# A change to a kernel

A Trainium2 kernel in raw Bass. Each change is traced through the code before it is run; then its result is given, and at the end why.

## The inputs

From the reference program:

~~~python
kernel_name = 'mk_xattn_ffn_d4_seqx_r8_df6a52'
~~~

The reference program's inputs, by name, type and shape:

~~~text
x: float32 [8, 56, 256]
ctx_2048: float32 [8, 1500, 256]
itok_BxS_0_1023: int32 [8, 56]
mask_BxS2_bk0: bool [8, 1500]
mask_BxS2_ff1: float32 [8, 1500]
L0_xattn_W_kvc: float32 [256, 64]
L0_xattn_W_dq: float32 [256, 96]
L0_xattn_W_uq: float32 [96, 2048]
L0_xattn_W_qr: float32 [96, 1024]
L0_xattn_W_uk: float32 [64, 2048]
L0_xattn_W_kr: float32 [64, 64]
L0_xattn_W_uv: float32 [64, 2048]
L0_xattn_W_o: float32 [2048, 256]
L0_ffn_W1: float32 [1024, 256]
L0_ffn_W2: float32 [256, 1024]
L1_ffn_gate_w: float32 [16, 256]
L1_ffn_expert_gate_up: float32 [16, 352, 256]
L1_ffn_expert_down: float32 [16, 256, 176]
L1_ffn_shared_gate_up: float32 [1408, 256]
L1_ffn_shared_down: float32 [256, 704]
L1_ffn_shared_gate_vec: float32 [1, 256]
L2_xattn_Wq: float32 [256, 256]
L2_xattn_bq: float32 [256]
L2_xattn_Wk: float32 [256, 256]
L2_xattn_bk: float32 [256]
L2_xattn_Wv: float32 [256, 256]
L2_xattn_bv: float32 [256]
L2_xattn_Wqf: float32 [64, 16]
L2_xattn_Wkf: float32 [64, 16]
L2_xattn_Wo: float32 [256, 256]
L2_xattn_bo: float32 [256]
L2_ffn_w_gate: float32 [704, 256]
L2_ffn_w_up: float32 [704, 256]
L2_ffn_w_down: float32 [256, 704]
L2_ffn_up_reorder_index: int32 [256]
L2_ffn_down_reorder_index: int32 [704]
L3_xattn_Wq: float32 [256, 2048]
L3_xattn_Wk: float32 [256, 2048]
L3_xattn_Wv: float32 [256, 2048]
L3_xattn_Wo: float32 [2048, 256]
L3_ffn_gate_w: float32 [256, 8]
L3_ffn_w_gate_up: float32 [8, 256, 1024]
L3_ffn_w_down: float32 [8, 512, 256]
L3_ffn_shared_gate_up: float32 [256, 1024]
L3_ffn_shared_down: float32 [512, 256]
~~~

## The kernel

This version passes the check below. Parts that the changes do not touch are left out, as marked.

~~~python
from contextlib import ExitStack
import numpy as np
import concourse.bass as bass
from concourse import mybir
F32 = mybir.dt.float32
BF16 = mybir.dt.bfloat16
I32 = mybir.dt.int32
U32 = mybir.dt.uint32
U8 = mybir.dt.uint8
ACT = mybir.ActivationFunctionType
ALU = mybir.AluOpType
AXIS = mybir.AxisListType
REDUCE = bass.bass_isa.ReduceOp
P = 128
B, S, D = 8, 56, 256
SP = 64
PAIRS = B // 2
T = B * SP
TOK = B * S
DC = D // P
# ... lines 21 to 52 left out
class Core:
    def __init__(self, nc, ctx, dram):
# ... lines 55 to 60 left out
        self.ident = sb("ident", [P, P])
# ... lines 62 to 69 left out
        self.psum = ctx.enter_context(nc.psum_tensor("psum", [P, 8, 512], F32))
# ... lines 71 to 119 left out
    def first_context_hi(self, act):
        act.sem_inc(self.t_hi_ready, AHEAD)
        act.wait_ge(self.memory_t_in[0], DMA)
        for c in range(DC):
            act.copy(self.t_parts[0][:, c, :], self.ctx_t[:, 0, c, :]).then_inc(self.t_hi_ready, 1)
        act.wait_ge(self.memory_w_in, 5 * DMA)
        for full, hi, _lo in self.memory_w_splits():
            act.copy(hi, full).then_inc(self.memory_w_hi, 1)
# ... lines 128 to 150 left out
    def new_norm(self, turned=True):
        k = self.norms
        self.norms += 1
        if turned:
# ... lines 155 to 158 left out
    def row_stats(self, dve, link, a):
# ... lines 160 to 165 left out
        dve.tensor_scalar(self.var_eps[:, 2 * a:2 * a + 2], self.mean_var[:, 2 * a:2 * a + 2, 1], EPS, None,
                          ALU.add).then_inc(self.ln_stats, 1)
# ... lines 168 to 178 left out
    def keep_busy(self, pe, n, bank=5):
        for _ in range(n):
            pe.matmul(self.psum[:, bank, :], self.idle[:, 0:P], self.idle[:, :], start=True, stop=True)
    def ln_tensor(self, pe, k):
        for i in range(PAIRS):
            pe.wait_ge(self.ln_rows, PAIRS * k + i + 1)
            for c in range(DC):
                ins = pe.transpose(self.psum[:, i // 2, (2 * c + i % 2) * P:(2 * c + i % 2 + 1) * P],
                                   self.xn_rows[:, i, c * P:(c + 1) * P], self.ident[:, :])
            if i % 2:
                ins.then_inc(self.ln_turned, 1)
    def ln_scalar(self, act, k, cols=None):
        for a in range(2):
            act.wait_ge(self.ln_turned, 2 * self.turn_of[k] + a + 1)
            act.copy((self.xn_cols if cols is None else cols)[:, :, 2 * a * P:(2 * a + 2) * P],
# ... lines 194 to 218 left out
H, HD = 16, 128
KVC, QC, R = 64, 96, 64
WIN = 9
GQ = 14
GROUPS = S // GQ
GR = GQ * WIN
HH = H // 2
ROW0 = GQ * HH
def window_attention(core):
    nc, dram, ps = core.nc, core.dram, core.psum
    k_ln = core.new_norm()
    dve0, Z = core.dve_n, AHEAD
    scale = 1.0 / float(np.sqrt(np.float32(HD + R)))
    ctx = ExitStack()
    with ctx:
# ... lines 234 to 245 left out
        w_o = sb("w_o", [P, H, D])
        w_vo = sb("w_vo", [P, HH, D])
# ... lines 248 to 270 left out
        vals = sb("vals", [GR, 2, GROUPS, KVC])
# ... lines 272 to 277 left out
        lat = sb("lat", [P, HH, T])
# ... lines 279 to 311 left out
        lat_ready = sem("w_lat_ready")
        out_mm = sem("w_out_mm")
# ... lines 314 to 320 left out
        def _(sp):
            sp.dma_start(core.ident[:, :], dram["c_ident"]).then_inc(core.const_ready, DMA)
# ... lines 323 to 332 left out
            for dst, src in ((w_uv_t, "w_uv_t"), (w_o, "w_o")):
                sp.dma_start(dst[:, :, :], dram[src]).then_inc(out_in, DMA)
        @block.gpsimd
        def _(pool):
# ... lines 337 to 349 left out
            pool.wait_ge(q_rot, 2 * HH)
            pool.wait_ge(q_abs, 1 + 2 * HH)
# ... lines 352 to 359 left out
        def _(pe):
# ... lines 361 to 384 left out
            for j in range(HH):
# ... lines 386 to 388 left out
                bank = 3 * (j % 2)
                pe.matmul(packed(ps[:, bank, 0:TOK]), w_abs[:, j * P:(j + 1) * P], lq, start=True, stop=True)
                for k in range(2):
                    ins = pe.matmul(packed(ps[:, bank + 1 + k, 0:TOK]), w_qr[:, k, j * P:(j + 1) * P], lq,
                                    start=True, stop=True)
                ins.then_inc(q_mm, 1)
            def value_output(a):
                if a:
                    pe.wait_ge(comp_ready, 4)
                for j in range(4 * a, 4 * a + 4):
                    for k in range(2):
                        ins = pe.matmul(ps[k * KVC:(k + 1) * KVC, 6 + j // 2 % 2, (j % 2) * D:(j % 2 + 1) * D],
                                        w_uv_t[:, j + k * HH, :], w_o[:, j + k * HH, :], start=True, stop=True)
                ins.then_inc(comp_mm, 1)
            def turn_rows(b):
# ... lines 404 to 408 left out
                for c, done in ((2, 0), (0, 1), (1, 2)):
                    if done and b >= 3:
                        pe.wait_ge(prob_t_ready, Z + 2 * (b - 3) + done)
                    for g in range(GROUPS):
                        ins = pe.transpose(ps[:, c, g * GR:(g + 1) * GR], got[:, b % 2, g, c * P:(c + 1) * P],
                                           core.ident[0:GR, 0:GR])
# ... lines 415 to 426 left out
            def turn_keys(b):
                if b >= B:
                    return
                for g in range(GROUPS):
                    ins = pe.transpose(ps[0:GR, 2, g * P:(g + 1) * P], keys[:, b % 2, g * GR:(g + 1) * GR],
                                       core.ident[:, :])
                ins.then_inc(val_mm, 1)
            def score(b):
# ... lines 435 to 439 left out
                for k in range(2):
                    for g in range(GROUPS):
                        ins = pe.matmul(ps[0:ROW0, 5 + k, g * GR:(g + 1) * GR],
                                        q_now[:, b % 2, g, k * HH:(k + 1) * HH, :].rearrange("p h q -> p (h q)"),
                                        keys[:, b % 2, g * GR:(g + 1) * GR], start=True, stop=True)
                ins.then_inc(score_mm, 1)
            def turn_probs(b):
                pe.wait_ge(normed, Z + b + 1)
                for k in range(2):
                    for g in range(GROUPS):
                        ins = pe.transpose(ps[0:GR, k, g * ROW0:(g + 1) * ROW0], prob[:, k, g * GR:(g + 1) * GR],
                                           core.ident[0:ROW0, 0:ROW0])
                    ins.then_inc(prob_turned, 1)
            def mix(b):
                pe.wait_ge(val_ready, Z + b + 1)
                pe.wait_ge(lat_ready, Z + b)
                pe.wait_ge(prob_t_ready, Z + 2 * b + 2)
                for g in range(GROUPS):
                    at = slice(g * ROW0, (g + 1) * ROW0)
                    for k in range(2):
# ... lines 460 to 471 stand in the diff
            pe.wait_ge(q_rot, 2 * HH)
            pe.wait_ge(q_abs, 1 + 2 * HH)
            turn_rows(0)
            project(0)
            value_output(1)
            turn_rows(1)
            pe.wait_ge(comp_ready, 5)
            score(0)
            project(1)
            turn_keys(0)
            turn_rows(2)
            for b in range(B):
# ... lines 484 to 495 stand in the diff
        def _(act):
            load_rows(act, 0)
            for dst, src in ((w_uq_t, "w_uq_t"), (w_uk_t, "w_uk_t")):
                act.dma_start(dst[:, :, :], dram[src]).then_inc(absorb_in, DMA)
            for x in (got_t_ready, key_latent, val_ready, exped, prob_t_ready):
                act.sem_inc(x, Z)
            core.ln_scalar(act, k_ln)
            act.wait_ge(comp_mm, 1)
            act.copy(w_abs[:, :], ps[0:QC, 3:5, :].rearrange("p a n -> p (a n)")).then_inc(comp_ready, 1)
            act.wait_ge(q_mm, 1)
            act.copy(q_lat[:, :], ps[0:QC, 7, :]).then_inc(q_abs, 1)
            act.wait_ge(comp_mm, 2)
            act.copy(w_key[:, :, KVC:P], ps[:, 6, 0:2 * P].rearrange("p (c k) -> p c k", c=2)[:, :, 0:R]) \
                .then_inc(comp_ready, 1)
            act.copy(w_key_sw[:, :, :], ps[:, 6, 0:2 * P].rearrange("p (c k) -> p c k", c=2)[:, :, R:P]) \
                .then_inc(comp_ready, 1)
            for j in range(HH):
                act.wait_ge(q_mm, 2 + j)
                for k in range(2):
                    act.copy(q_cat[0:KVC, :, 2 * j + k, :],
                             ps[k * KVC:(k + 1) * KVC, 3 * (j % 2), 0:TOK]
                             .rearrange("p (n q) -> p n q", q=GQ)).then_inc(q_abs, 1)
            def value_output(a):
                act.wait_ge(comp_mm, 3 + a)
                act.copy(w_vo[:, 4 * a:4 * a + 4, :].rearrange("p j n -> p (j n)"),
                         ps[:, 6:8, :].rearrange("p a n -> p (a n)")).then_inc(comp_ready, 1)
            def turned_rows(b):
# ... lines 523 to 526 left out
                for c in range(2):
                    act.copy(got_t[:, c, :], ps[:, c, 0:gt]).then_inc(got_t_ready, 1)
            def latent_keys(b):
# ... lines 530 to 533 left out
                act.copy(keys[0:KVC, b % 2, :], ps[0:KVC, 3, 0:gt]).then_inc(key_latent, 1)
            def values(b):
# ... lines 536 to 539 left out
                act.copy(vals[:, b % 2, :, :],
# ... lines 541 to 551 left out
            def turned_probs(b):
                for k in range(2):
                    act.wait_ge(prob_turned, Z + 2 * b + k + 1)
                    act.wait_ge(lat_mm, Z + b)
                    act.copy(prob_t[:, k, :], ps[0:GR, k, 0:GROUPS * ROW0]).then_inc(prob_t_ready, 1)
# ... lines 557 to 571 left out
        def _(dve):
            link = InOrder(dve, core.dve_step, dve0)
            for x in (key_ready, score_sb, maxed, normed, lat_ready):
# ... lines 575 to 585 left out
            link(dve.tensor_scalar(row_f[:, :], seg_k[:, :], win_k[:, 0:1], 0.0, ALU.add, ALU.max))
            link(dve.tensor_scalar(row_c[:, :], row_f[:, :], float(LK - 1), None, ALU.min))
            dve.tensor_tensor(rows_at[:, :], row_c[:, :], seq_row[:, :], ALU.add).then_inc(rows_known, 1)
            n_g = B * GROUPS
            link(dve.tensor_tensor(kid[:, :, :], seg_r[:, :].unsqueeze(2).to_broadcast([ROW0, n_g, WIN]),
                                   win_r[:, :].unsqueeze(1).to_broadcast([ROW0, n_g, WIN]), ALU.add))
# ... lines 592 to 594 left out
            link(dve.tensor_tensor(mask[:, :, :].rearrange("p n (q w) -> p n q w", w=WIN),
                                   diag[:, :].rearrange("p (q w) -> p q w", w=WIN).unsqueeze(1)
                                   .to_broadcast([ROW0, n_g, GQ, WIN]),
                                   outside[:, :, :].unsqueeze(2).to_broadcast([ROW0, n_g, GQ, WIN]), ALU.add))
            dve.wait_ge(query_in, DMA * 2)
            for j in range(HH):
                bank = 3 * (j % 2)
                dve.wait_ge(q_mm, 2 + j)
                link(dve.tensor_tensor(packed(rope_a[:, :]), packed(ps[:, bank + 1, 0:TOK]),
                                       rope_q[:, 0:1, :].to_broadcast([P, B, S]), ALU.mult))
                link(dve.tensor_tensor(packed(rope_b[:, :]), packed(ps[:, bank + 2, 0:TOK]),
                                       rope_q[:, 1:2, :].to_broadcast([P, B, S]), ALU.mult))
                for k in range(2):
                    r = slice(k * R, (k + 1) * R)
                    dve.tensor_tensor(q_cat[KVC:P, :, 2 * j + k, :],
                                      rope_a[r, :].rearrange("p (n q) -> p n q", q=GQ),
                                      rope_b[r, :].rearrange("p (n q) -> p n q", q=GQ), ALU.add) \
# ... lines 612 to 619 left out
            def rotary_keys(b):
# ... lines 621 to 628 left out
                dve.tensor_tensor(keys[KVC:P, b % 2, :], keys[KVC:P, b % 2, :], key_sin[KVC:P, :], ALU.add) \
                    .then_inc(key_ready, 1)
            def scored(b):
# ... lines 632 to 636 left out
                dve.scalar_tensor_tensor(scores[:, b % 2, :, :], ps[0:ROW0, 5:7, 0:gt], scale,
                                         mask[:, b * GROUPS:(b + 1) * GROUPS, :].rearrange("p g r -> p (g r)")
                                         .unsqueeze(1).to_broadcast([ROW0, 2, gt]),
                                         ALU.mult, ALU.add).then_inc(score_sb, 1)
# ... lines 641 to 650 left out
            def mixed(b):
                dve.wait_ge(lat_mm, Z + b + 1)
                dst = lat[:, :, b * SP:b * SP + S].rearrange("p j (g q) -> p g j q", g=GROUPS)
                dve.tensor_copy(dst, ps[:, 7, 0:GROUPS * ROW0].rearrange("p (g j q) -> p g j q", g=GROUPS, q=GQ)) \
                    .then_inc(lat_ready, 1)
# ... lines 656 to 667 left out
            for a in range(2):
                dve.wait_ge(out_mm, a + 1)
                link(dve.tensor_tensor(core.x_rows[:, 2 * a:2 * a + 2, :].rearrange("p i d -> p (i d)"),
                                       core.x_rows[:, 2 * a:2 * a + 2, :].rearrange("p i d -> p (i d)"),
                                       ps[:, 3 + a, :], ALU.add))
# ... lines 673 to 675 left out
        core.freed = (out_mm, 2)
FF0 = 1024
FT0 = FF0 // P
# ... lines 679 to 681 left out
def lookup_ffn(core):
    nc, dram, ps = core.nc, core.dram, core.psum
# ... lines 684 to 686 left out
    with ctx:
# ... lines 688 to 690 left out
        w2 = sb("f_w2", [P, FT0, D])
        tenths = sb("f_tenths", [P, 2, TOK])
        act_t = sb("f_act_t", [P, FT0, T])
        sem = core.sem
        w1_in, w2_in, up_mm, rounded, acted, out_mm = (sem("f_" + n) for n in
                                               ("w1_in", "w2_in", "up_mm", "rounded", "acted", "out_mm"))
# ... lines 697 to 707 left out
        def _(pe):
            core.ln_tensor(pe, k_ln)
            pe.wait_ge(core.ln_cols, core.cols_ready(k_ln))
            pe.wait_ge(w1_in, DMA)
            for f in range(FT0):
                if f >= 4:
                    pe.wait_ge(rounded, f - 3)
                for c in range(DC):
# ... lines 716 to 725 stand in the diff
                if i % 2:
                    ins.then_inc(out_mm, 1)
        @block.scalar
        def _(act):
            core.ln_scalar(act, k_ln)
            for f in range(FT0):
                act.wait_ge(rounded, f + 1)
                act.activation(unpad(act_t[:, f, :]), packed(tenths[:, f % 2, :]), ACT.Gelu_apprx_tanh,
                               scale=STEP).then_inc(acted, 1)
            core.first_context_hi(act)
        @block.vector
        def _(dve):
            link = InOrder(dve, core.dve_step, dve0)
            link(dve.memset(act_t[:, :, :], 0.0))
            for f in range(FT0):
                dve.wait_ge(up_mm, f + 1)
                if f >= 2:
                    dve.wait_ge(acted, f - 1)
                t = tenths[:, f % 2, :]
                link(dve.tensor_scalar(t, ps[:, 2 + f % 4, 0:TOK], 1.0 / STEP, QMIN, ALU.mult, ALU.max))
                link(dve.tensor_scalar(t, t, QMAX, ROUND, ALU.min, ALU.add))
                dve.tensor_scalar(t, t, ROUND, None, ALU.subtract).then_inc(rounded, 1)
            core.first_context_lo(dve)
            for a in range(2):
                dve.wait_ge(out_mm, a + 1)
                rows = core.x_rows[:, 2 * a:2 * a + 2, :].rearrange("p i d -> p (i d)")
                link(dve.tensor_tensor(rows, rows, ps[:, (7, 0)[a], :], ALU.add))
# ... lines 753 to 755 left out
        core.freed = (out_mm, 2)
NH2, HD2, FD2 = 16, 16, 64
HP = NH2 // 2
# ... lines 759 to 764 left out
FG = 512
# ... lines 766 to 770 left out
def memory_attention_and_features(core):
    nc, dram, ps = core.nc, core.dram, core.psum
    k_ln = core.new_norm()
    dve0, pool0, Z = core.dve_n, core.pool_n, AHEAD
    fp8 = core.fp8_weights
    ctx = ExitStack()
    with ctx:
# ... lines 778 to 802 left out
        v_now = sb("v_now", [KP, 2, 2, HP, VW])
# ... lines 804 to 806 left out
        names = ("r_in", "mask_in", "scored", "q_staged",
                 "score_mm", "maxed", "mask_read", "exped", "turned", "turned_sb", "out_mm", "added",
                 "kt_mm", "k_hi_ready", "k_lo_ready", "v_mm", "v_sb",
                 "feat_mm", "feat_act", "key_summed", "sum_mm", "sum_sb", "sum_turned", "sum_kept")
        (r_in, mask_in, scored, q_staged,
         score_mm, maxed, mask_read, exped, turned, turned_sb, out_mm, added,
# ... lines 813 to 822 left out
        def _(sp):
# ... lines 824 to 830 left out
            with sp.Fori(1, PAIRS) as n:
# ... lines 832 to 840 left out
                sp.wait_ge(out_mm, Z + n)
# ... lines 842 to 858 left out
        def _(pe):
            for s in (score_mm, turned, out_mm, kt_mm, v_mm, feat_mm, sum_mm, sum_turned):
# ... lines 861 to 877 left out
            def turn_probs(n):
                pe.wait_ge(exped, Z + n + 1)
                pe.wait_ge(feat_act, Z + 2 * KT * (2 * n + 1) - 4)
                for u in range(3):
                    if u == 2:
                        pe.wait_ge(turned_sb, Z + 3 * n + 1)
                    for x in range(4):
                        t = 4 * u + x
                        ins = pe.transpose(ps[0:KP, u % 2, x * P:(x + 1) * P], prob[:, t * KP:(t + 1) * KP],
                                           core.ident[:, :])
                    ins.then_inc(turned, 1)
            def mix(n):
                pe.wait_ge(turned_sb, Z + 3 * n + 3)
# ... lines 891 to 895 left out
                ins.then_inc(out_mm, 1)
# ... lines 897 to 945 left out
            def add_sums(b, u):
# ... lines 947 to 950 left out
                for x in range(2):
                    for p in range(HP):
# ... lines 953 to 957 left out
            def key_sums(b):
                pe.wait_ge(key_summed, Z + KT * (b + 1))
                for p in range(HP):
# ... lines 961 to 966 left out
            def turn_sums(b):
                pe.wait_ge(sum_sb, Z + b + 1)
                for q in range(HP // 2):
                    ins = pe.transpose(ps[:, 3, q * P:(q + 1) * P], sums_sb[:, q * P:(q + 1) * P],
                                       core.ident[:, :])
# ... lines 972 to 996 left out
        def _(act):
            for s in (exped, turned_sb, k_hi_ready, v_sb, feat_act, sum_sb):
                act.sem_inc(s, Z)
            def split_context(b, n, k):
                act.wait_ge(v_mm, Z + ROUNDS * b)
                act.wait_ge(t_in[k], DMA * (n + 1))
                for c in range(DC):
                    act.copy(t_hi[:, c, :], ctx_t[:, k, c, :]).then_inc(t_hi_ready, 1)
# ... lines 1005 to 1013 left out
            def rounds(b):
                for u in range(ROUNDS):
# ... lines 1016 to 1023 left out
                    for x in range(2):
                        act.wait_ge(feat_mm, Z + KT * b + 2 * u + x + 1)
                        for h in range(2):
                            act.activation(feat[:, u % 2, x, h, :], ps[0:KP, bank_of(u, 2 * x + h), :], ACT.Relu) \
# ... lines 1028 to 1030 left out
            def turned_probs(n):
                for u in range(3):
                    act.wait_ge(turned, Z + 3 * n + u + 1)
                    act.copy(prob_t[:, 4 * u:4 * u + 4, :].rearrange("p t q -> p (t q)"),
                             ps[0:KP, u % 2, :]).then_inc(turned_sb, 1)
            def keep_sums(b):
                act.wait_ge(sum_mm, Z + (ROUNDS + 1) * (b + 1))
                act.wait_ge(sum_turned, Z + b)
                act.copy(sums_sb[:, :], ps[:, 7, :]).then_inc(sum_sb, 1)
# ... lines 1040 to 1052 left out
        def _(dve):
# ... lines 1054 to 1061 left out
            def mask_scores(n):
# ... lines 1063 to 1069 left out
                dve.wait_ge(turned, Z + 3 * n)
                dve.scalar_tensor_tensor(prob[:, :].rearrange("p (m n) -> p m n", m=3), ps[:, 0:3, 0:KN],
                                         1.0 / 16.0, mask_add.rearrange("p (m n) -> p m n", m=3),
                                         ALU.mult, ALU.add).then_inc(scored, 1)
# ... lines 1074 to 1076 left out
            def add_out(n):
# ... lines 1078 to 1080 left out
                dve.wait_ge(out_mm, Z + n + 1)
                row = core.x_rows[:, n, :]
                dve.scalar_tensor_tensor(row, ps[:, 2, 0:D], inv[:, 0:1], row,
                                         ALU.mult, ALU.add).then_inc(added, 1)
# ... lines 1085 to 1112 left out
            def sequence(b, each_tile=None):
                dve.wait_ge(key_summed, Z + KT * b)
                link(dve.tensor_copy(mask_now[:, :], mask2[:, b, :]))
                for e in range(6):
                    dve.wait_ge(k_hi_ready, Z + 6 * b + e + 1)
                    at = slice((e % 3) * KN, (e % 3 + 1) * KN)
                    dve.scalar_tensor_tensor(k_lo[:, e // 3, at], ps[:, 4 + e % 3, 0:KN],
                                             b_k[:, e // 3:e // 3 + 1], k_hi[:, e // 3, at].bitcast(F32),
                                             ALU.add, ALU.subtract).then_inc(k_lo_ready, 1)
# ... lines 1122 to 1125 left out
                for u in range(ROUNDS):
# ... lines 1127 to 1132 left out
                    for x in range(2):
# ... lines 1134 to 1139 left out
                        else:
                            dve.wait_ge(key_summed, Z + KT * b + t + x)
                            dve.scalar_tensor_tensor(feat_sum[:, :, :], feat[:, u % 2, x, :, :],
                                                     mask_now[:, t + x:t + x + 1], feat_sum[:, :, :],
                                                     ALU.mult, ALU.add).then_inc(key_summed, 1)
# ... lines 1145 to 1151 left out
                    split_context(b + 1, (b + 1) % 2)
                if not second:
                    add_out(n)
                elif n + 1 < PAIRS:
                    mask_scores(n + 1)
            for a in range(2):
                core.norm_rows(dve, k_ln + 1, a)
            keep_kv(B - 1)
            core.dve_n = link.n
        core.freed = (sum_turned, Z + B)
def linear_attention(core):
    nc, dram, ps = core.nc, core.dram, core.psum
    k_ln = core.new_norm()
    dve0 = core.dve_n
    ctx = ExitStack()
    with ctx:
        def sb(name, shape, dt=F32):
            return ctx.enter_context(nc.sbuf_tensor("l_" + name, shape, dt))
        w_q = sb("w_q", [P, DC, D])
        w_o = sb("w_o", [P, DC, D])
        w_qf = sb("w_qf", [P, FG])
# ... lines 1173 to 1175 left out
        q_t = sb("q_t", [P, 2, T])
        feat_t = sb("feat_t", [P, HP, T])
        den = sb("den", [P, PAIRS, NH2])
        vals = sb("vals", [P, PAIRS, D])
        bias = sb("bias", [P, PAIRS, D])
        vals_t = sb("vals_t", [P, DC, T])
        sem = core.sem
        wq_in, w_in, q_mm, q_sb, feat_mm, feat_even, feat_odd, att_mm, divided, turned, turned_sb, out_mm = (sem("l_" + n) for n in (
            "wq_in", "weights_in", "q_mm", "q_sb", "feat_mm", "feat_even", "feat_odd", "att_mm", "divided", "turned", "turned_sb",
            "out_mm"))
        loads = ((w_qf[:, :], "l_w_qf"), (w_o[:, :, :], "l_w_o"))
# ... lines 1187 to 1202 left out
        def _(pe):
            pe.wait_ge(core.retired, 1)
            core.keep_busy(pe, 11)
# ... lines 1206 to 1209 left out
                for c in range(DC):
                    ins = pe.matmul(ps[:, 2 + g, :], w_q[:, c, g * P:(g + 1) * P], core.xn_cols[:, c, :],
                                    start=(c == 0), stop=(c == DC - 1))
                ins.then_inc(q_mm, 1)
            pe.wait_ge(w_in, n_in)
            for p in range(HP):
                if p % 4 == 0:
                    pe.wait_ge(q_sb, p // 4 + 1)
# ... lines 1218 to 1246 stand in the diff
            act.wait_ge(core.retired, 1)
            core.ln_scalar(act, k_ln)
            act.wait_ge(wq_in, 2 * DMA)
            for g in range(2):
                act.wait_ge(q_mm, g + 1)
                act.activation(q_t[:, g, :], ps[:, 2 + g, :], ACT.Identity, bias=b_q[:, g:g + 1]) \
                    .then_inc(q_sb, 1)
# ... lines 1254 to 1262 stand in the diff
            link = InOrder(dve, core.dve_step, dve0)
            dve.wait_ge(w_in, n_in)
            for p in range(1, HP, 2):
                dve.wait_ge(feat_mm, p + 1)
                dve.tensor_scalar(feat_t[:, p, :], ps[:, (4 + p) % 8, :], 0.0, None, ALU.max).then_inc(feat_odd, 1)
            for i in range(PAIRS):
                dve.wait_ge(att_mm, i + 1)
                got = ps[:, i, 0:HP * BW].rearrange("p (h w) -> p h w", w=BW)
                row = vals[:, i, :].rearrange("p (h e) -> p h e", e=HD2)
                bias_row = bias[:, i, :].rearrange("p (h e) -> p h e", e=HD2)
                each = den[:, i, :].rearrange("p (h k) -> p h k", k=2)
                link(dve.tensor_copy(each, got[:, :, 2 * HD2:BW]))
                link(dve.tensor_tensor(bias_row, b_v[:, :].rearrange("p (h e) -> p h e", e=HD2),
                                       den[:, i, :].unsqueeze(2).to_broadcast([P, NH2, HD2]), ALU.mult))
                link(dve.tensor_tensor(vals[:, i, :].rearrange("p (h e) -> p h e", h=HP),
                                       bias[:, i, :].rearrange("p (h e) -> p h e", h=HP),
                                       got[:, :, 0:2 * HD2], ALU.add))
                link(dve.tensor_scalar(den[:, i, :], den[:, i, :], 1e-8, None, ALU.add))
                link(dve.reciprocal(den[:, i, :], den[:, i, :]))
                dve.tensor_tensor(row, row, den[:, i, :].unsqueeze(2).to_broadcast([P, NH2, HD2]),
                                  ALU.mult).then_inc(divided, 1)
            for i in range(PAIRS):
                link(dve.tensor_tensor(core.x_rows[:, i, :], core.x_rows[:, i, :], b_o[:, :], ALU.add))
# ... lines 1286 to 1292 stand in the diff
                    link(dve.tensor_reduce(core.row_peak[:, 0:2], core.xn_rows[:, 0:2, :], AXIS.X, ALU.max,
                                           apply_absolute_value=True))
                core.norm_rows(dve, k_ln + 1, a)
            core.dve_n = link.n
        core.freed = (out_mm, 2)
FF2 = 704
FT2 = -(-FF2 // P)
# ... lines 1300 to 1308 left out
class Fp8Weights:
    def __init__(self, core, ctx):
        def sb(name, shape, dt=F32):
            return ctx.enter_context(core.nc.sbuf_tensor("q_" + name, shape, dt))
        self.core = core
        self.order = sb("order", [P, FT2], I32)
        self.rows = sb("w_rows", [P, 2, FT2, D])
# ... lines 1316 to 1322 left out
        core = self.core
        sp.dma_start(self.order[:, :], core.dram["q_order"]).then_inc(core.fp8_order_in, DMA)
        sp.dma_start(self.down[:, :, :], core.dram["q_w_down"]).then_inc(core.fp8_down_in, DMA)
    def gather(self, pool):
        core = self.core
        pool.wait_ge(core.fp8_order_in, DMA)
        for k, src in enumerate(("q_w_gate", "q_w_up")):
            for f in range(FT2):
                pool.indirect_dma_start(self.rows[:, k, f, :], None, core.dram[src],
                                        bass.IndirectOffsetOnAxis(ap=self.order[:, f:f + 1], axis=0)) \
                    .then_inc(core.fp8_rows_in, DMA)
    def tile(self, n):
        if n < 2 * FT2:
            return self.rows[:, n // FT2, n % FT2, :], self.rows_hi[:, n // FT2, n % FT2, :]
# ... lines 1337 to 1347 left out
    def round(self, pool, link, n):
        core = self.core
# ... lines 1350 to 1353 left out
        link(pool.tensor_tensor(w, w, unit, ALU.add))
# ... lines 1355 to 1358 left out
def quantised_ffn(core):
    nc, dram, ps = core.nc, core.dram, core.psum
    k_ln = core.new_norm(turned=False)
    dve0, pool0 = core.dve_n, core.pool_n
    ctx = ExitStack()
    with ctx:
# ... lines 1365 to 1367 left out
        w_parts = (fp8.rows_hi[:, :, :, :].bitcast(F32), fp8.rows[:, :, :, :])
# ... lines 1369 to 1390 left out
        (w_turned, w_cols_ready, peak_known, peak_all, x_quant, x_turned,
         x_cols_ready, up_mm, silued, hid_ready, peak2_known, peak2_all, hid_quant,
         scales_known, scaled_once, hid_scaled, hid_turned, hid_cols_ready,
         out_mm, row_scales) = (sem("q_" + n) for n in (
            "w_turned", "w_cols_ready", "peak_known", "peak_all",
            "x_quant", "x_turned", "x_cols_ready", "up_mm", "silued", "hid_ready", "peak2_known", "peak2_all",
            "hid_quant", "scales_known", "scaled_once", "hid_scaled", "hid_turned", "hid_cols_ready", "out_mm", "row_scales"))
# ... lines 1398 to 1405 left out
        def _(pe):
            def peaks_by_row(bank, known, turned):
                pe.wait_ge(known, 1)
                pe.transpose(ps[:, bank, 0:P], spread[:, :], core.ident[:, :]).then_inc(turned, 1)
            n = 0
            pe.wait_ge(core.fp8_rounded, FP8_TILES)
            for k in range(2):
                for f in range(FT2):
                    if n >= 6:
                        pe.wait_ge(w_cols_ready, n - 5)
                    for m, part in enumerate(w_parts):
                        for c in range(DC):
                            ins = pe.transpose(ps[:, 2 + n % 6, m * D + c * P:m * D + (c + 1) * P],
                                               part[:, k, f, c * P:(c + 1) * P], core.ident[:, :])
                    ins.then_inc(w_turned, 1)
                    n += 1
            for f in range(FT2):
                w = min(P, FF2 - f * P)
                if f == 1:
                    peaks_by_row(1, peak_known, peak_all)
                pe.wait_ge(w_cols_ready, n - 5)
                for m, part in enumerate(wd_parts):
                    for c in range(DC):
                        ins = pe.transpose(ps[0:w, 2 + n % 6, m * D + c * P:m * D + (c + 1) * P],
# ... lines 1430 to 1436 stand in the diff
                    for c in range(DC):
                        ins = pe.transpose(ps[:, h, (2 * c + i % 2) * P:(2 * c + i % 2 + 1) * P],
                                           xq[:, i, c * P:(c + 1) * P], core.ident[:, :])
                ins.then_inc(x_turned, 1)
            turn_x(0)
            pe.wait_ge(w_cols_ready, 3 * FT2)
# ... lines 1443 to 1459 left out
            core.keep_busy(pe, 22)
            def turn_hid(i):
# ... lines 1462 to 1464 left out
                for f in range(FT2):
                    w = min(P, FF2 - f * P)
                    ins = pe.transpose(ps[0:w, 2 * (i % 2) + f // 4, (f % 4) * P:(f % 4 + 1) * P],
                                       hid[:, i, f * P:f * P + w], core.ident[:, :])
                ins.then_inc(hid_turned, 1)
            turn_hid(0)
            for i in range(PAIRS):
# ... lines 1472 to 1480 left out
                if i % 2:
                    ins.then_inc(out_mm, 1)
            core.keep_busy(pe, 8)
        @block.scalar
        def _(act):
            n = 0
            for k in range(2):
                for f in range(FT2):
                    act.wait_ge(w_turned, n + 1)
                    act.copy(w_cols[:, :, k, :, f * P:(f + 1) * P],
# ... lines 1491 to 1493 left out
            for f in range(FT2):
                w = min(P, FF2 - f * P)
                act.wait_ge(w_turned, n + 1)
                act.copy(wd_cols[0:w, :, f, :], ps[0:w, 2 + n % 6, :].rearrange("p (m d) -> p m d", m=2)) \
                    .then_inc(w_cols_ready, 1)
                n += 1
            for h in range(2):
                act.wait_ge(x_turned, h + 1)
                act.copy(xq_cols[:, :, 2 * h * P:(2 * h + 2) * P],
# ... lines 1503 to 1518 left out
            for i in range(PAIRS):
# ... lines 1520 to 1523 left out
                act.copy(hid_cols[:, i % 2, 0:4, :].rearrange("p f n -> p (f n)"), ps[:, b, :]) \
                    .then_inc(hid_cols_ready, 1)
                act.copy(hid_cols[:, i % 2, 4, :], ps[:, b + 1, 0:P]).then_inc(core.act_step, 1)
                act.copy(hid_cols[0:FF2 % P, i % 2, 5, :], ps[0:FF2 % P, b + 1, P:2 * P]) \
                    .then_inc(hid_cols_ready, 1)
        @block.vector
        def _(dve):
# ... lines 1531 to 1535 left out
            def global_scale(rows_peak, g, known, turned, bank):
                link(dve.tensor_reduce(g[:, 0:1], rows_peak[:, :], AXIS.X, ALU.max))
                dve.tensor_copy(spread[:, :], g[:, 0:1].to_broadcast([P, P])).then_inc(known, 1)
                dve.wait_ge(turned, 1)
                link(dve.tensor_reduce(g[:, 1:2], ps[:, bank, 0:P], AXIS.X, ALU.max))
# ... lines 1541 to 1547 left out
            for h in range(2):
                rows = slice(2 * h, 2 * h + 2)
# ... lines 1550 to 1553 left out
                exponents(xq[:, rows, :], x_unit[:, rows, :])
                link(dve.tensor_tensor(xq[:, rows, :], xq[:, rows, :], x_unit[:, rows, :], ALU.add))
# ... lines 1556 to 1573 left out
            for i in range(PAIRS):
# ... lines 1575 to 1580 left out
                link(dve.tensor_tensor(hid[:, i, :], hid[:, i, :], unit[:, :], ALU.add))
# ... lines 1582 to 1584 left out
            for i in range(PAIRS):
                dve.wait_ge(out_mm, i // 2 + 1)
                row = core.x_rows[:, i, :]
                ins = dve.scalar_tensor_tensor(row, ps[:, 6 + i // 2, (i % 2) * D:(i % 2 + 1) * D],
                                               hid_scale[:, i:i + 1], row, ALU.mult, ALU.add)
# ... lines 1590 to 1594 left out
        core.freed = (out_mm, 2)
RT = H * S // P
WS = 4
def full_attention(core):
    nc, dram, ps = core.nc, core.dram, core.psum
    k_ln = core.new_norm()
    dve0, Z = core.dve_n, AHEAD
    ctx = ExitStack()
    with ctx:
# ... lines 1604 to 1634 left out
        names = ("first_in", "raw_in", "t_hi_ready", "t_lo_ready", "r_hi_ready", "r_lo_ready", "head_mm",
                 "x_lo_ready", "w_hi_ready", "w_lo_ready", "head_hi_ready", "head_lo_ready",
                 "fold_mm", "fold_sb", "q_staged", "q_hi_ready", "q_lo_ready", "score_mm", "maxed", "exped", "turned",
                 "p_hi_ready", "p_lo_ready", "mix_mm", "mix_sb", "mix_turned", "mix_kept", "v_mm", "v_hi_ready", "v_lo_ready", "mixed_hi_ready", "mixed_lo_ready",
                 "out_mm", "half_mm",
                 "cleared")
        (first_in, raw_in, t_hi_ready, t_lo_ready, r_hi_ready, r_lo_ready, head_mm,
         x_lo_ready, w_hi_ready, w_lo_ready, head_hi_ready, head_lo_ready,
         fold_mm, fold_sb, q_staged, q_hi_ready, q_lo_ready, score_mm, maxed, exped, turned,
         p_hi_ready, p_lo_ready, mix_mm, mix_sb, mix_turned, mix_kept, v_mm, v_hi_ready, v_lo_ready, mixed_hi_ready, mixed_lo_ready,
         out_mm, half_mm,
# ... lines 1646 to 1709 left out
        def _(pe):
            for x in (head_mm, fold_mm, score_mm, turned, mix_mm, mix_turned, v_mm, out_mm):
                pe.sem_inc(x, Z)
            core.keep_busy(pe, 12)
            core.ln_tensor(pe, k_ln)
            core.keep_busy(pe, 10)
# ... lines 1716 to 1756 left out
            def turn_mixed(n, x):
                pe.wait_ge(mix_sb, Z + n + 1)
                for c in range(DC):
                    ins = pe.transpose(ps[:, 6 + x % 2, D + c * P:D + (c + 1) * P],
                                       mixed[:, x % 2, c * P:(c + 1) * P], core.ident[:, :])
# ... lines 1762 to 1773 left out
            def turn_probs(n, x):
                pe.wait_ge(exped, Z + n + 1)
                for u in range(3):
                    for y in range(4):
                        t = 4 * u + y
                        ins = pe.transpose(ps[0:KP, 3 * (x % 2) + u, y * P:(y + 1) * P],
                                           prob[:, x % 2, t * KP:(t + 1) * KP], core.ident[:, :])
                    ins.then_inc(turned, 1)
# ... lines 1782 to 1822 left out
            def output(n, s):
                pe.wait_ge(v_lo_ready, Z + n + 1)
                pe.wait_ge(w_lo_ready, Z + H + n + 1)
                for t in range(PAIRS):
                    for v, wt in split(head_parts, w_parts):
                        ins = pe.matmul(ps[:, t // 2, (t % 2) * D:(t % 2 + 1) * D],
                                        v[:, s % 2, t * P:(t + 1) * P], wt[:, s, D:2 * D],
                                        start=False, stop=False, skip_group_check=True)
                    if t == 1:
                        ins.then_inc(half_mm, 1)
                ins.then_inc(out_mm, 1)
            for n in range(H):
                value(n, n % WS)
                if n:
                    output(n - 1, (n - 1) % WS)
            output(H - 1, WS - 1)
            core.keep_busy(pe, 14)
        @block.scalar
        def _(act):
# ... lines 1842 to 1844 left out
            def split_turned(b, s, c):
                act.wait_ge(raw_in, DMA * 2 * b)
                act.wait_ge(score_mm, Z + RT * (b - 1))
                act.copy(t_hi[:, s, c, :], raw_t[:, c, :]).then_inc(t_hi_ready, 1)
            def split_quarter(k):
                act.wait_ge(first_in, DMA * WS)
                part = slice(k % 2 * LK // 2, (k % 2 + 1) * LK // 2)
                act.copy(t_hi[:, 0, k // 2, part], raw_t[:, k // 2, part]).then_inc(t_hi_ready, 1)
            def split_rows(b, u):
                act.wait_ge(raw_in, DMA * (2 * b + 1))
                act.wait_ge(mix_mm, Z + 3 * (RT * b - 1) + u + 1)
                act.copy(r_hi[:, 4 * u:4 * u + 4, :], raw_r[:, 4 * u:4 * u + 4, :]).then_inc(r_hi_ready, 1)
            def split_weights(n, i, s):
                act.wait_ge(w_in[s], DMA * (i + 1))
                act.wait_ge(fold_mm, Z + n - WS + 1)
                act.copy(w_hi[:, s, :], w[:, s, :]).then_inc(w_hi_ready, 1)
            split_weights(0, 0, 0)
            core.ln_scalar(act, k_ln, x_hi)
            def queries(n, s):
                act.wait_ge(head_mm, Z + n + 1)
                act.wait_ge(fold_mm, Z + n - 1)
                act.copy(head_hi[:, s % 2, 0:TOK], ps[:, 2 + s % 2, 0:TOK]).then_inc(head_hi_ready, 1)
            def split_queries(n, x):
                act.wait_ge(q_staged, Z + n + 1)
                act.wait_ge(score_mm, Z + n - 1)
                act.copy(q_hi[:, x % 2, :, :], q_tile[:, x % 2, :, :]).then_inc(q_hi_ready, 1)
# ... lines 1871 to 1886 left out
            def exp(n, x):
                act.wait_ge(maxed, Z + n + 1)
                act.wait_ge(turned, Z + 3 * (n - 1))
# ... lines 1890 to 1893 left out
            def keep_mixed(i, x, n):
                act.wait_ge(mix_turned, Z + n + 1)
                act.copy(query_tile(i, x), ps[:, 6 + x % 2, D:2 * D].rearrange("p (c n) -> p c n", c=DC)) \
                    .then_inc(mix_kept, 1)
            def attention(i, first=False, last=False):
                for x in range(2 * RT):
                    n = i * 2 * RT + x
                    b, r = x // RT, x % RT
                    for u in range(3):
                        act.wait_ge(turned, Z + 3 * n + u + 1)
                        act.wait_ge(mix_mm, Z + 3 * n + u - 2)
                        act.copy(p_hi[:, 4 * u:4 * u + 4, :].rearrange("p t n -> p (t n)"),
# ... lines 1906 to 1928 left out
            def split_outputs(n):
                s = n % WS
                act.wait_ge(w_in[s], DMA * (turns + n // WS + 1))
                act.wait_ge(out_mm, Z + n - WS + 1)
                act.copy(w_hi[:, s, :], w[:, s, :]).then_inc(w_hi_ready, 1)
                act.wait_ge(mix_kept, Z + B * RT)
                act.wait_ge(v_mm, Z + n - 1)
                act.copy(mixed_hi[:, s % 2, :, :].rearrange("p c (b q) -> p c b q", b=B),
# ... lines 1937 to 1939 left out
            for n in range(H):
                act.wait_ge(v_mm, Z + n + 1)
                act.wait_ge(out_mm, Z + n - 1)
                act.copy(unpad(head_hi[:, n % 2, :]), packed(ps[:, 2 + n % 2, 0:TOK])).then_inc(v_hi_ready, 1)
# ... lines 1944 to 1946 left out
        def _(dve):
# ... lines 1948 to 2077 left out
            for a, done in enumerate((half_mm, out_mm)):
                dve.wait_ge(done, (Z if a else 0) + H)
                rows = core.x_rows[:, 2 * a:2 * a + 2, :].rearrange("p i d -> p (i d)")
                link(dve.tensor_tensor(rows, rows, ps[:, a, :], ALU.add))
# ... lines 2082 to 2085 left out
        core.freed = (out_mm, Z + H)
# ... lines 2087 to 2089 left out
def moe(core, tag, experts, top_k, tiles, shared_gate, per_owner, more_stages):
    nc, dram, ps = core.nc, core.dram, core.psum
# ... lines 2092 to 2096 left out
    with ctx:
# ... lines 2098 to 2101 left out
        before = sb("before", [P, experts, experts])
# ... lines 2103 to 2159 left out
        def _(pe):
# ... lines 2161 to 2195 left out
            def turn_out():
                for c in range(DC):
                    pe.wait_ge(cols_sb, c + 1)
                    for t in range(PAIRS):
                        ins = pe.transpose(ps[:, 2 + t // 2, t % 2 * D + c * P:t % 2 * D + (c + 1) * P],
                                           out_cols[:, c, t * P:(t + 1) * P], core.ident[:, :])
# ... lines 2202 to 2208 left out
            for t in range(PAIRS):
                ins = pe.transpose(ps[0:ne, 7, t * P:(t + 1) * P], combine[:, t, :], core.ident[:, :])
# ... lines 2211 to 2227 left out
            if shared_gate:
                core.keep_busy(pe, 8)
        @block.scalar
        def _(act):
            core.ln_scalar(act, k_ln)
            for c in range(DC):
                act.wait_ge(core.ln_cols, core.cols_ready(k_ln))
                act.copy(x_hi[:, c, :], core.xn_cols[:, c, :]).then_inc(x_hi_ready, 1)
            def split_weights(n, i, s):
# ... lines 2237 to 2239 left out
                act.copy(w_hi[:, s, :], w[:, s, :]).then_inc(w_hi_ready, 1)
# ... lines 2241 to 2252 left out
            def hidden(n, s, first=False):
# ... lines 2254 to 2256 left out
                act.copy(hid_hi[:, s % 2, :], hid[:, s % 2, :]).then_inc(hid_hi_ready, 1)
# ... lines 2258 to 2262 left out
            act.copy(comb[0:ne, :], ps[0:ne, 7, :]).then_inc(comb_hi_ready, 1)
# ... lines 2264 to 2281 left out
            act.copy(unpad(out_cols[:, 0, :]), packed(ps[:, 0, 0:TOK])).then_inc(cols_sb, 1)
        @block.vector
        def _(dve):
# ... lines 2285 to 2315 left out
            link(dve.tensor_reduce(rank[:, :, :], g4, AXIS.X, ALU.add))
# ... lines 2317 to 2319 left out
            link(dve.tensor_reduce(total[:, :], prob[:, :, :], AXIS.X, ALU.add))
            link(dve.reciprocal(total[:, :], total[:, :]))
            if shared_gate:
                dve.wait_ge(exped, 2)
                link(dve.tensor_scalar(sig[:, :], sig[:, :], 1.0, None, ALU.add))
# ... lines 2325 to 2358 left out
            for a in range(2):
                dve.wait_ge(out_turned, a + 1)
                rows = core.x_rows[:, 2 * a:2 * a + 2, :].rearrange("p i d -> p (i d)")
# ... lines 2362 to 2368 left out
        core.freed = (out_turned, 2)
# ... lines 2370 to 2475 left out
        core = Core(nc, ctx, dram)
# ... lines 2477 to 2505 left out
~~~

## The check

Each version is built for the chip and then run in the instruction-level simulator with its race detector on. The run must end, and the outputs must be finite and agree with the reference within bounds. A version can fail by a data race, a semaphore race, a deadlock, NaN or inf, wrong values, a read of memory that it has not written, or a refusal by the build. The simulator fills memory that was never written with NaN and refuses most reads of bytes that still belong to an earlier tile.

## Change 1, to the kernel above

~~~diff
--- before.py
+++ after.py
@@ -460,12 +460,13 @@
                         ins = pe.matmul(ps[k * KVC:(k + 1) * KVC, 7, at], vals[:, b % 2, g, :], prob_t[:, k, at],
                                         start=True, stop=True)
                 ins.then_inc(lat_mm, 1)
-            def output(i):
-                pe.wait_ge(lat_ready, Z + 2 * i + 2)
-                for j in range(HH):
+            def output(i, heads=range(HH)):
+                if heads[0] == 0:
+                    pe.wait_ge(lat_ready, Z + 2 * i + 2)
+                for j in heads:
                     ins = pe.matmul(ps[:, 3 + i // 2, (i % 2) * D:(i % 2 + 1) * D], lat[:, j, i * P:(i + 1) * P],
                                     w_vo[:, j, :], start=(j == 0), stop=(j == HH - 1))
-                if i % 2:
+                if i % 2 and heads[-1] == HH - 1:
                     ins.then_inc(out_mm, 1)
             pe.wait_ge(out_in, DMA * 2)
             value_output(0)
@@ -484,12 +485,15 @@
                 score(b + 1)
                 project(b + 2)
                 turn_keys(b + 1)
-                if b >= B - 2:
-                    output(b - (B - 2))
+                if b == B - 2:
+                    output(0, range(HH - 4))
                 if b == B - 1:
-                    output(2)
+                    output(1)
+                    output(2, range(HH - 4))
                 turn_probs(b)
                 turn_rows(b + 3)
+                if b >= B - 2:
+                    output((0, 2)[b - (B - 2)], range(HH - 4, HH))
                 mix(b)
             output(3)
         @block.scalar
@@ -716,10 +720,11 @@
                     ins = pe.matmul(packed(ps[:, 2 + f % 4, 0:TOK]), w1[:, c, f * P:(f + 1) * P], core.tok(c),
                                     start=(c == 0), stop=(c == DC - 1))
                 ins.then_inc(up_mm, 1)
-            pe.wait_ge(acted, FT0)
             pe.wait_ge(w2_in, DMA)
             for i in range(PAIRS):
                 for f in range(FT0):
+                    if i == 0:
+                        pe.wait_ge(acted, f + 1)
                     ins = pe.matmul(ps[:, (7, 0)[i // 2], (i % 2) * D:(i % 2 + 1) * D],
                                     act_t[:, f, i * P:(i + 1) * P], w2[:, f, :],
                                     start=(f == 0), stop=(f == FT0 - 1))
@@ -1218,29 +1223,29 @@
                 r = slice((p % 4) * QUAD, (p % 4 + 1) * QUAD)
                 pe.matmul(ps[:, (4 + p) % 8, :], w_qf[r, (p % 4) * P:(p % 4 + 1) * P], q_t[r, p // 4, :],
                           start=True, stop=True).then_inc(feat_mm, 1)
-            pe.wait_ge(feat_even, HP // 2)
-            pe.wait_ge(feat_odd, HP // 2)
             for b in range(B):
                 for p in range(HP):
+                    if b == 0:
+                        pe.wait_ge(feat_odd if p % 2 else feat_even, p // 2 + 1)
                     ins = pe.matmul(ps[(b % 2) * SP:(b % 2 + 1) * SP, b // 2, p * BW:(p + 1) * BW],
                                     feat_t[:, p, b * SP:(b + 1) * SP], core.kv_sums[:, b, p, :],
                                     start=True, stop=True)
                 if b % 2:
                     ins.then_inc(att_mm, 1)
-            for i in range(PAIRS):
-                pe.wait_ge(divided, i + 1)
-                for c in range(DC):
-                    ins = pe.transpose(ps[:, 4 + c, i * P:(i + 1) * P], vals[:, i, c * P:(c + 1) * P],
-                                       core.ident[:, :])
-            ins.then_inc(turned, 1)
-            pe.wait_ge(turned_sb, DC)
-            for i in range(PAIRS):
-                for c in range(DC):
-                    ins = pe.matmul(ps[:, i // 2, (i % 2) * D:(i % 2 + 1) * D],
-                                    vals_t[:, c, i * P:(i + 1) * P], w_o[:, c, :],
-                                    start=(c == 0), stop=(c == DC - 1))
-                if i % 2:
-                    ins.then_inc(out_mm, 1)
+            for a in range(2):
+                for i in (2 * a, 2 * a + 1):
+                    pe.wait_ge(divided, i + 1)
+                    for c in range(DC):
+                        ins = pe.transpose(ps[:, 4 + a, (2 * c + i % 2) * P:(2 * c + i % 2 + 1) * P],
+                                           vals[:, i, c * P:(c + 1) * P], core.ident[:, :])
+                ins.then_inc(turned, 1)
+                pe.wait_ge(turned_sb, a + 1)
+                for i in (2 * a, 2 * a + 1):
+                    for c in range(DC):
+                        ins = pe.matmul(ps[:, 6 + a, (i % 2) * D:(i % 2 + 1) * D],
+                                        vals_t[:, c, i * P:(i + 1) * P], w_o[:, c, :],
+                                        start=(c == 0), stop=(c == DC - 1))
+                ins.then_inc(out_mm, 1)
             core.keep_busy(pe, 8)
         @block.scalar
         def _(act):
@@ -1254,9 +1259,10 @@
             for p in range(0, HP, 2):
                 act.wait_ge(feat_mm, p + 1)
                 act.activation(feat_t[:, p, :], ps[:, (4 + p) % 8, :], ACT.Relu).then_inc(feat_even, 1)
-            act.wait_ge(turned, 1)
-            for c in range(DC):
-                act.copy(vals_t[:, c, :], ps[:, 4 + c, :]).then_inc(turned_sb, 1)
+            for a in range(2):
+                act.wait_ge(turned, a + 1)
+                act.copy(vals_t[:, :, 2 * a * P:(2 * a + 2) * P],
+                         ps[:, 4 + a, :].rearrange("p (c n) -> p c n", c=DC)).then_inc(turned_sb, 1)
         @block.vector
         def _(dve):
             dve.wait_ge(core.retired, 1)
@@ -1286,7 +1292,7 @@
             for a in range(2):
                 dve.wait_ge(out_mm, a + 1)
                 rows = core.x_rows[:, 2 * a:2 * a + 2, :].rearrange("p i d -> p (i d)")
-                link(dve.tensor_tensor(rows, rows, ps[:, a, :], ALU.add))
+                link(dve.tensor_tensor(rows, rows, ps[:, 6 + a, :], ALU.add))
                 core.row_stats(dve, link, a)
                 if a:
                     dve.wait_ge(core.ln_rows, PAIRS * (k_ln + 1) + 2)
@@ -1430,7 +1436,7 @@
                                            part[:, c, f * P:f * P + w], core.ident[:, :])
                 ins.then_inc(w_turned, 1)
                 n += 1
-            core.keep_busy(pe, 2, bank=0)
+            core.keep_busy(pe, 7, bank=0)
             def turn_x(h):
                 for i in (2 * h, 2 * h + 1):
                     pe.wait_ge(x_quant, i + 1)
~~~

### Trace

1. The diff, hunk by hunk.
 - Window `output(i, heads)`: head loop split, `lat_ready` wait only when heads start at 0, `out_mm` increment only when they end at 7; banks 3 and 4.
 - Window main loop: output 0 (b=6) and output 2 (b=7) are cut into heads 0..3 before `turn_probs` and heads 4..7 after `turn_rows`.
 - Lookup FFN: the single wait `acted >= FT0` becomes `acted >= f + 1` inside i=0; banks 7 and 0.
 - Linear attention PE: full waits on `feat_even` and `feat_odd` become per-p waits in b=0; banks 0..3. Transposes move to bank 4+a, output to bank 6+a, per half.
 - Linear attention ACT: `vals_t` copied per half, `turned_sb` once per half.
 - Linear attention DVE: residual add reads bank 6+a.
 - Quantised FFN: `keep_busy` in bank 0 goes from 2 to 7 matmuls.

2. Window output counts. `output(0, range(4))` has heads[0]=0, so it waits `lat_ready >= Z+2`; j=0 has start, j=3 has no stop. `output(0, range(4, 8))` skips the wait, and its last j=7 has stop. i=0 gives no increment. At b=7, `output(1)` is whole: wait Z+4, increment at heads[-1]=7, so `out_mm`=1. `output(2, ...)` waits Z+6, and `output(3)` increments to 2. DVE waits for 1 and 2, so the counts agree.

3. Do accumulations in bank 3 or 4 get their bits cleared while open? The Trainium skill's PSUM page says a first matmul clears the written bits of the whole bank on its quadrants. Output 0 is open in bank 3 across `turn_probs(6)`, which writes banks 0 and 1, and `turn_rows(9)`, which names banks 2, 0 and 1 and has no batch 9 among B=8. Its second half precedes `mix(6)` and the whole of b=7, so `output(1)`'s clearing of bank 3 comes after output 0 is complete. Output 2 is open in bank 4 across `turn_probs(7)`, and closes before `output(3)` starts in bank 4. No printed matmul intrudes.

4. Lookup FFN: is any `act_t` tile read early? For i=0, f=0 PE waits `acted >= 1`; f=7 waits 8. i=1..3 follow all eight waits. Pad columns come from DVE's `memset`, linked ahead of the chain that raises `rounded`, and ACT's `acted` follows `rounded`; so the zeros are ordered too. Bank 7 is written while DVE may read banks `2 + f % 4`, that is 2..5: no shared bank. Bank 0 is first written at i=2, after f=7 was acted, and PE waited `ln_cols` earlier. This closes.

5. Linear attention, features. Feature p goes to bank `(4 + p) % 8`: p=0..3 to banks 4, 5, 6, 7 and p=4..7 to banks 0, 1, 2, 3. PE issues all eight, then starts the b loop. ACT takes p=0, 2, 4, 6 in turn, each raising `feat_even`; DVE takes p=1, 3, 5, 7, each raising `feat_odd`. So the read of bank 0 (p=4) is ACT's third, completed when `feat_even` is 3.

6. Attention for b=0 writes `ps[(b % 2) * SP:(b % 2 + 1) * SP, b // 2, p * BW:(p + 1) * BW]`: partitions 0..63 of bank 0. Per-p waits:
 - p=0: `feat_even >= 1`, met after ACT read bank 4.
 - p=1: `feat_odd >= 1`.
 - p=2: `feat_even >= 2`, met after ACT read bank 6.
 - p=3: `feat_odd >= 2`.
 - p=4: `feat_even >= 3`, first to cover the read of bank 0.
 
 Is the p=0 write to bank 0 ordered after ACT's read of feature 4 there? Its wait covers feature 0 only. The removed lines `pe.wait_ge(feat_even, HP // 2)` and `pe.wait_ge(feat_odd, HP // 2)` were what kept bank 0 untouched until every feature was read.

7. Could another line order them? Before the b loop PE waits `w_in`, `q_sb >= 1` and `q_sb >= 2`; `q_sb` is raised by ACT's Identity activations on banks 2 and 3, all before the Relu loop. The hunk prints everything from the feature matmul to the attention matmul, with no other wait. ACT's p=4 activation waits only `feat_mm >= 5`, which states that PE wrote the feature, and nothing holds PE afterwards. PE thus may write columns 0..BW-1 of bank 0 while ACT is on p=0's successor p=2, with feature 4 unread.

8. The overlap is real: ACT reads all 128 partitions and 512 columns of bank 0 for p=4, and PE writes partitions 0..63 from column 0. Same bytes, two engines, no order. Beyond the overwritten features, the Trainium skill's PSUM page says a TensorE write and a ScalarE read of one bank and quadrant at once is a collision, so even disjoint columns would need a wait.

9. Do later b trips add to it? b=0, p=6 waits `feat_even >= 4` and p=7 waits `feat_odd >= 4`, so b=2 onwards (banks 1..3) starts with all features read. The exposure is bank 0 with p=0..3.

10. The halves in linear attention. Transposes for a=0 fill bank 4 with (c, i%2) blocks; the ACT copy rearranges bank 4 as (c, 256 columns) into `vals_t[:, :, 0:256]`, matching i=0, 1. `turned` reaches 1 then 2, `turned_sb` 1 then 2, `out_mm` 1 then 2, as awaited. Outputs go to banks 6 and 7, whose features 2 and 3 were read, and DVE reads 6+a. Values and counts agree.

11. The quantised FFN's weight transposes use banks 2..7, and the linear add now reads banks 6 and 7. The lines opening that PE block are left out, so whether a wait on `core.freed` stands there cannot be settled. The seven busy matmuls write bank 0 before `turn_x(0)` on the same engine, which overwrites it in issue order.

12. Weighing: the window split and the lookup waits hold, and so do the values and counts of the halves. The per-p feature waits leave attention's first writes to bank 0 unordered with ACT's read of feature 4, and no schedule supplies the missing edge. Wrong values could follow, but the race detector meets the unordered pair first. The forecast is a data race in bank 0.

Verdict before the run: it fails with a data race (chance of passing: 4 in 100).

### Result

The version failed with a data race.

~~~text
PsumBankConflict: PSUM bank conflict (core 0): Activation READ(psum) and the earlier PE WRITE(psum) both use PSUM bank 0, partitions 0-31, and nothing orders them: the earlier instruction is PE instruction #4189 and engine Activation is only synchronized with PE instructions through #4184.
Prior Instruction I-7422 :  PE Matmult wait:S[l_feat_odd]>=1 out=[dt.float32@psum_set+34:[[4096, 64], [1, 34]]] in=[dt.float32@kv_sums_set+34:[[2176, 128], [1, 34]], dt.float32@l_feat_t_set+512:[[4096, 128], [1, 64]]] start_tensor_calc=True stop_tensor_calc=True tile_size=(128, 64) tile_position=(0, 0) 
Current Instruction I-7536 : ACT Activation wait:S[l_feat_mm]>=5 out=[dt.float32@l_feat_t_set+2048:[[4096, 128], [1, 512]]] in=[dt.float32@psum_set:[[4096, 128], [1, 512]], 0, 1, 0] func=ActivationFunctionType.Relu  update:S[l_feat_even]++1
~~~

## Trying a fix

Steps 6 and 7 found this: #4189 is an attention matmul in bank 0, I-7536 the Relu of feature 4. PE needs `feat_even` at 3 first. Likewise, DVE's reads of banks 6 and 7 likely race the next block's weight transposes; banks 0 and 1 wait for `peak_known`.

~~~diff
--- before.py
+++ after.py
@@ -1227,5 +1227,5 @@
                 for p in range(HP):
                     if b == 0:
-                        pe.wait_ge(feat_odd if p % 2 else feat_even, p // 2 + 1)
+                        pe.wait_ge(feat_odd if p % 2 else feat_even, p // 2 + 1 if p % 2 else max(3, p // 2 + 1))
                     ins = pe.matmul(ps[(b % 2) * SP:(b % 2 + 1) * SP, b // 2, p * BW:(p + 1) * BW],
                                     feat_t[:, p, b * SP:(b + 1) * SP], core.kv_sums[:, b, p, :],
@@ -1243,5 +1243,5 @@
                 for i in (2 * a, 2 * a + 1):
                     for c in range(DC):
-                        ins = pe.matmul(ps[:, 6 + a, (i % 2) * D:(i % 2 + 1) * D],
+                        ins = pe.matmul(ps[:, a, (i % 2) * D:(i % 2 + 1) * D],
                                         vals_t[:, c, i * P:(i + 1) * P], w_o[:, c, :],
                                         start=(c == 0), stop=(c == DC - 1))
@@ -1293,5 +1293,5 @@
                 dve.wait_ge(out_mm, a + 1)
                 rows = core.x_rows[:, 2 * a:2 * a + 2, :].rearrange("p i d -> p (i d)")
-                link(dve.tensor_tensor(rows, rows, ps[:, 6 + a, :], ALU.add))
+                link(dve.tensor_tensor(rows, rows, ps[:, a, :], ALU.add))
                 core.row_stats(dve, link, a)
                 if a:
~~~

The wait at p=0 now covers ACT's third Relu, the only reader of a feature in bank 0; `feat_even` reaches 4, so no deadlock arises. Output half a enters bank a after `divided` reached 2 or 4, so attention there was read. The next block enters banks 0 and 1 only behind `peak_known`. Left-out uses of banks in the window and lookup blocks remain the risk, and it is small. Chance of passing: 88 in 100.

The patched version passed the check.

The run confirms that the patched version ends without a race; it was not run on a chip. The `feat_even` floor of 3 cures the reported fault and gives up the start of attention after one even feature. Moving the output from banks 6 and 7 back to 0 and 1 undoes two lines of the change, the output matmul's bank and the add's, on a guess about left-out lines: no run showed a race there, and neither edit was tested alone.

## Why change 1 failed

The rule, from the message and the Trainium skill's PSUM page, is that no two engines may use one bank and quadrant at the same time. ScalarE's wait on `feat_mm` says that feature 4 was written, not that bank 0 stays untouched while it is read. Before the change the bank was shared too, but the full waits on `feat_even` and `feat_odd` held PE until all eight features were read.

A chip could raise the collision or read overwritten features: harm is possible (not run).

The trace in hindsight. Steps 6 to 8 decided it. The message names p=1's write where step 6 asked about p=0's; step 9's exposure, "bank 0 with p=0..3", takes in both.

Step 4 has one false phrase: "Bank 0 is first written at i=2". In that block `ln_tensor` writes bank 0 earlier, for its i=0 and 1; i=2 is the first output write there. The `ln_cols` wait that the step cites stands between them.

Step 3 relied on left-out opening lines for `turn_rows(9)`. Step 11 has a false phrase too: "The lines opening that PE block are left out". From `def _(pe):` on they are printed, and the first six weight transposes, into banks 2 to 7, follow only a wait on `core.fp8_rounded`, with none on `core.freed`. Whether anything left out ordered them after the add's reads of banks 6 and 7 stays open, since the patched version reads bank `a` again. The window split, the lookup waits and the halved transposes remain in the patched version.

To carry over. When one full wait is split into waits per item, check for each early write which engine still has to read the old contents of that PSUM bank, and whether that item's own wait, or one that the writing engine passed before it, covers that read.
